# Filler matmuls on the tensor engine during the layer 0 edge loop, aimed at the unused half of the iota PSUM tensor

A Trainium2 kernel in raw Bass, reviewed for correctness before it was run.

## The reference

~~~python
import numpy as np
import jax
import jax.numpy as jnp
def _softmax(x, axis=-1):
    return jax.nn.softmax(x, axis=axis)
def _gelu(x):
    return jax.nn.gelu(x, approximate=True)
def _silu(x):
    return jax.nn.silu(x)
def _sigmoid(x):
    return jax.nn.sigmoid(x)
def _layernorm(x, axis=-1, eps=1e-05):
    m = jnp.mean(x, axis=axis, keepdims=True)
    v = jnp.var(x, axis=axis, keepdims=True)
    return (x - m) / jnp.sqrt(v + eps)
def _scatter_add(tgt, idx, src, axis=0):
    return tgt.at[idx].add(src)
def _segment_sum(src, seg, n):
    return jax.ops.segment_sum(src, seg, n)
kernel_name = 'mk_gnn_resnorm_d2_gnn_r8_ac1039'
def setup_inputs(seed: int=0):
    np.random.seed(seed)
    _w = jnp.asarray
    def _rec_inputs():
        import jax
        import jax.numpy as jnp
        _gk = jax.random.key(seed)
        x = -0.0009044 + 1 * jax.random.normal(jax.random.fold_in(_gk, 1), (12500, 32), jnp.float32)
        src = jax.random.randint(jax.random.fold_in(_gk, 2), (400000,), 0, 12500, jnp.int32)
        dst = jax.random.randint(jax.random.fold_in(_gk, 3), (400000,), 0, 12500, jnp.int32)
        _o = jnp.argsort(dst, stable=True)
        src = src[_o]
        dst = dst[_o]
        edge_attr_32 = -9.77346e-05 + 0.999888 * jax.random.normal(jax.random.fold_in(_gk, 12), (400000, 32), jnp.float32)
        return (x, src, dst, edge_attr_32)
    x, src, dst, edge_attr_32 = _rec_inputs()
    def _L0_gnn_setup():
        import jax, jax.numpy as jnp
        import numpy as np
        N_NODES = 6250
        N_EDGES = 200000
        D_FEAT = 32
        key = jax.random.key(seed)
        k1, k2, k3, k4 = jax.random.split(key, 4)
        node_feat = jax.random.normal(k1, (N_NODES, D_FEAT), dtype=jnp.float32)
        edge_feat = jax.random.normal(k2, (N_EDGES, D_FEAT), dtype=jnp.float32)
        eps = jnp.zeros((1,), dtype=jnp.float32)
        src = jax.random.randint(k3, (N_EDGES,), 0, N_NODES, dtype=jnp.int64)
        dst = jax.random.randint(k4, (N_EDGES,), 0, N_NODES, dtype=jnp.int64)
        return {'node_feat': node_feat, 'edge_feat': edge_feat, 'eps': eps, 'src': src, 'dst': dst}
    _L0_gnn_all = _L0_gnn_setup()
    _L0_gnn_in = {k: v for k, v in _L0_gnn_all.items() if k in ('eps',)}
    del _L0_gnn_all
    def _L1_gnn_setup():
        import jax, jax.numpy as jnp
        import numpy as np
        N_NODES = 12500
        key = jax.random.key(seed)
        k1, k2, k3 = jax.random.split(key, 3)
        node_f = jax.random.normal(k1, (N_NODES, 32), dtype=jnp.float32)
        src = jax.random.randint(k2, (200000,), 0, N_NODES, dtype=jnp.int64)
        dst = jax.random.randint(k3, (200000,), 0, N_NODES, dtype=jnp.int64)
        return {'node_f': node_f, 'src': src, 'dst': dst}
    _L1_gnn_all = _L1_gnn_setup()
    _L1_gnn_in = {k: v for k, v in _L1_gnn_all.items() if k in ()}
    del _L1_gnn_all
    return {'x': x, 'src': src, 'dst': dst, 'edge_attr_32': edge_attr_32, 'L0_gnn_eps': _L0_gnn_in['eps']}
def reference(x, src, dst, edge_attr_32, L0_gnn_eps):
    import jax
    import jax.numpy as jnp
    def _L0_gnn_ref(node_feat, edge_feat, eps, src, dst):
        import jax, jax.numpy as jnp
        import numpy as np
        N_NODES = 6250
        N_EDGES = 200000
        D_FEAT = 32
        m = jax.nn.relu(node_feat[src] + edge_feat)
        neigh = jax.ops.segment_sum(m, dst, num_segments=node_feat.shape[0])
        return (1.0 + eps[0]) * node_feat + neigh
    def _L1_gnn_ref(node_f, src, dst):
        import jax, jax.numpy as jnp
        import numpy as np
        N_NODES = 12500
        n = node_f.shape[0]
        ones = jnp.ones(src.shape[0], dtype=node_f.dtype)
        out_deg = jnp.clip(jax.ops.segment_sum(ones, src, num_segments=n), 1.0)
        in_deg = jnp.clip(jax.ops.segment_sum(ones, dst, num_segments=n), 1.0)
        x = node_f * jax.lax.rsqrt(out_deg)[:, None]
        agg = jax.ops.segment_sum(x[src], dst, num_segments=n)
        return agg * jax.lax.rsqrt(in_deg)[:, None]
    x = _layernorm(x + _L0_gnn_ref(x, edge_attr_32, L0_gnn_eps, src, dst), axis=-1)
    x = _layernorm(x + _L1_gnn_ref(x, src, dst), axis=-1)
    return x
_drawn_inputs = setup_inputs
def setup_inputs(seed=0):
    import zlib
    import numpy as np
    out = dict(_drawn_inputs(seed))
    spreads = {}
    factors = {}
    for name, (base, spread) in spreads.items():
        noise = np.random.default_rng([zlib.crc32(name.encode()), seed]).standard_normal(out[name].shape)
        drawn = base * np.exp(spread * noise) if base else spread * noise
        out[name] = jnp.asarray(drawn.astype(out[name].dtype))
    for name, factor in factors.items():
        out[name] = (out[name] * factor).astype(out[name].dtype)
    return out
~~~

## The kernel before

This version passed the check below.

Parts that the change does not touch are left out, as marked.

~~~python
import concourse.bass as bass
from concourse import mybir
from contextlib import ExitStack
F32, BF16, F16, I32, U32 = mybir.dt.float32, mybir.dt.bfloat16, mybir.dt.float16, mybir.dt.int32, mybir.dt.uint32
ALU = mybir.AluOpType
ACT = mybir.ActivationFunctionType
AX = mybir.AxisListType
P = 128
PARTS = 3
SPAN = 5
LN_EPS = 1e-5
ROUND = 12582912.0
def build(nc, x, src, dst, edge, eps, out, table, x1):
    N, D = x.shape
    E = src.shape[0]
    J = 25
    GE = P * J
    G = E // GE
    W = P
    X = 32
    L = X - 1
    WD = 108
    Y = 512 - WD
    YQ = Y // 4
    C = -(-N // P)
    DE = D + 1
    D3 = PARTS * D
    TAIL = N - (P - 1) * C
    JA = 13
    R = X + D3
    BANDS = [(0, P - 16), (P - 16, P - 1)]
    NC = G
    TP = 100
    JT = GE // TP
    KEYS = C * SPAN
    CH = 8
    CC, CS = C // 2, CH * SPAN
    HB = JT // CH - 1
    BT, LT = HB * CH, CH
    BP, CP, LP = BT // 2, CH // 2, LT // 2
    HT = [JT // 2, JT - JT // 2]
    HS = [n * SPAN for n in HT]
# ... lines 43 to 47 left out
    stash = [nc.dram_tensor(f"stash{k}", ((NC + 1) // 2, P, HB, 2, CC * CS), BF16, kind="Internal").ap() for k in range(2)]
    degree_d = nc.dram_tensor("degree_d", (L * Y,), F32, kind="Internal").ap()
    with ExitStack() as ctx:
        def allocators(stack):
            return (lambda name, shape, dt=F32: stack.enter_context(nc.sbuf_tensor(name, shape, dt)),
                    lambda name: stack.enter_context(nc.psum_tensor(name, [P, 512], F32)))
        sb, pb = allocators(ctx)
        def sem(name):
            return ctx.enter_context(nc.semaphore(name))
# ... lines 57 to 60 left out
        low = sb("low", [P, 2])
        ident = sb("ident", [P, P])
        fold = sb("fold", [D3, D])
        fold_r = sb("fold_r", [R, DE])
        ones = sb("ones", [P, 1])
        ones_row = sb("ones_row", [1, P])
        iota_bank = pb("iota_ps")
        row_words = iota_bank[:, 0:KEYS // 2]
        iota_ps = row_words.bitcast(F16)
        eps_t = sb("eps_t", [P, 1])
# ... lines 71 to 103 left out
        V, A, PE = Tally(s_v), Tally(s_a), Tally(s_pe)
# ... lines 105 to 136 left out
        with nc.Block() as block:
# ... lines 138 to 143 left out
            def _(ve):
# ... lines 145 to 159 left out
                n = V(ve.tensor_scalar(high[:, :], high[:, :], ROUND, ROUND, ALU.add, ALU.subtract))
                V(ve.tensor_scalar(ident[:, :], iota[:, :], col[:, 0:1], None, ALU.is_equal))
                ve.wait_ge(s_v, n)
                for q, m in enumerate((D, SPAN)):
# ... lines 164 to 173 left out
        def layer_0():
# ... lines 175 to 196 left out
            with ExitStack() as own:
# ... lines 198 to 230 left out
                built = [own.enter_context(nc.psum_tensor(f"built{k}", [P, 2, 512], F32)) for k in range(2)]
# ... lines 232 to 255 left out
                IN = 64
                TB = 512 // NC
                ROUNDS = [(what, t, min(TB, JT - t)) for what in range(2) for t in range(0, JT, TB)]
                HALVES = [(0, JA), (JA, J)]
# ... lines 260 to 294 left out
                def prepare_pe(te):
                    te.wait_ge(s_v, n_first)
                    PE(te.transpose(misc[0:JT, 0:NC], c_first[:, :], ident[0:NC, 0:NC]))
                    te.wait_ge(s_v, n_keys)
                    for k, (what, t, m) in enumerate(ROUNDS):
                        if k >= 2:
                            te.wait_ge(s_a, k - 1)
                        for q in range(m):
                            turned = (c_hi, c_key)[what][:, t + q, :]
                            last = te.transpose(turn[k % 2][0:TP, q * NC:(q + 1) * NC], turned, ident[0:NC, 0:NC])
                        PE(last)
                    te.wait_ge(s_v, n_base)
                    PE(te.matmul(spread[:, 0:G], ones_row[:, :], first[0:1, :], start=True, stop=True))
                    te.wait_ge(s_v, n_bad)
                    for h in range(2):
                        te.matmul(misc[0:HS[h], h * NC:(h + 1) * NC], pick[:, h, 0:HS[h]], first[:, :], start=True, stop=True)
                    PE(te.matmul(misc[0:1, 2 * NC:2 * NC + 1], bad[:, :], ones[0:NC, :], start=True, stop=True))
                def part(n, h):
                    j0, j1 = HALVES[h]
# ... lines 314 to 316 left out
                with nc.Block() as block:
# ... lines 318 to 360 left out
                            def lo_hot(h):
                                j0, j1 = HALVES[h]
                                return ve.tensor_tensor(msg[:, j0:j1, 1:X], iota_ps[:, 0:L].unsqueeze(1).to_broadcast([P, j1 - j0, L]),
                                                        s_lo[:, j0:j1, 0:1].to_broadcast([P, j1 - j0, L]), ALU.is_equal)
                            if isinstance(g, int) and g == 0:
                                ve.wait_ge(s_a, len(ROUNDS))
                                ve.wait_ge(s_v, n_ready)
                                tables(0, 0)
                                chunk(0, 0, 0)
                            def sums_out():
                                ve.wait_ge(z_agg, g - 1)
                                ve.tensor_tensor(degree[:, :], degree[:, :], agg_degree, ALU.add)
                                ve.tensor_copy(taken[:, :], agg).then_inc(z_taken, 1)
                            if isinstance(g, int) and g == G:
                                ve.wait_ge(z_part2[1], g - 1)
                                indices()
                                sums_out()
                                ve.wait_ge(z_idx[3], g)
                                dst_hot(0)
                                hi_hot(0)
                                hi_hot(1)
                                dst_hot(1)
                                lo_hot(1)
                                add(0)
                                left(0)
                                for k in range(2):
                                    ve.wait_ge(z_stash[k], (NC + 1 - k) // 2 * 16)
                                ve.memset(x_0[P - 32:P, TAIL:C, :], 0.0).then_inc(z_clear, 1)
                                last_part(0)
                                lo_hot(0).then_inc(z_hot, 1)
                                add(1)
                                left(1)
                                last_part(1)
                            else:
                                if sends(g):
                                    add(0)
                                if builds(g):
                                    chunk(g, k, 1)
                                if sends(g):
                                    left(0)
                                    indices()
                                if adds(g):
                                    sums_out()
                                if builds(g):
                                    chunk(g, k, 2)
                                if sends(g):
                                    last_part(0)
                                    ve.wait_ge(z_idx[3], g)
                                    dst_hot(0)
                                    add(1)
                                    hi_hot(0)
                                    left(1)
                                    lo_hot(0).then_inc(z_hot, 1)
                                    hi_hot(1)
                                    lo_hot(1)
                                    dst_hot(1)
                                    last_part(1)
                            if adds(g):
                                base = ve.value_load(first_i[0:1, bass.ds(g - 2, 1)], min_val=0, max_val=N - 1)
                                ve.wait_ge(z_folded, g - 1)
                                window = acc[:, bass.ds(base, WD)]
                                ve.tensor_tensor(window, window, folded, ALU.add)
                                ve.tensor_reduce(counted[D:DE, bass.ds(g - 2, 1)], folded[D:DE, :], AX.X, ALU.add).then_inc(z_acc, 1)
                            if not isinstance(g, int) or g + 1 < G:
                                tables(g + 1, 1 - k)
                                chunk(g + 1, 1 - k, 0)
                        turns(ve, step)
                        ve.wait_ge(z_acc, G)
                        n = V(ve.tensor_reduce(count[D:DE, :], counted[D:DE, :], AX.X, ALU.add))
                        ve.wait_ge(s_v, n)
                        V(ve.tensor_scalar(lost[D:DE, :], count[D:DE, :], float(E), None, ALU.not_equal))
                    @block.sync
                    def _(sp):
                        def load_ids(g, slot, n, s):
                            for p0, p1 in [(0, P - 1), (P - 1, P)]:
                                for ids, ids_d in ((src, src_t), (dst, dst_t)):
                                    sp.dma_start(ids_d[p0:p1, slot:slot + n, :],
                                                 ids[bass.ds(g * GE, n * GE)].rearrange("(k p j) -> p k j", k=n, j=J)[p0:p1]).then_inc(s, 16)
                        def load_edge(g, slot, n, s_e):
                            sp.dma_start(edge_t[:, slot:slot + n, :, :].rearrange("p k j d -> p k (j d)"),
                                         edge[bass.ds(g * GE, n * GE), :].rearrange("(k p j) d -> p k (j d)", k=n, j=J)).then_inc(s_e, 16)
                        load_ids(0, 0, 1, z_in0)
                        sp.dma_start(c_dst.rearrange("g j p -> g (j p)"), dst.rearrange("(g e) -> g e", e=GE)).then_inc(s_prep[0], 16)
                        sp.dma_start(c_src.rearrange("g j p -> g (j p)"), src.rearrange("(g e) -> g e", e=GE)).then_inc(s_prep[1], 16)
                        load_ids(1, 1, 1, z_in[0])
                        load_edge(0, 0, 1, z_edge0)
                        load_edge(1, 1, 1, z_edge[0])
                        load_ids(2, 2, 2, z_in[1])
                        load_edge(2, 2, 2, z_edge[1])
                        sp.dma_start(eps_t[:, :], eps.unsqueeze(0).to_broadcast([P, 1])).then_inc(s_x, 16)
                        def step(g, slot, u):
                            if slot % 2 == 0 and (not isinstance(g, int) or 2 <= g < G - 2):
                                sp.wait_ge(z_copy[1], g)
                                sp.sem_inc(s_mark, 1)
                                sp.wait_ge(z_idx[3], g)
                                n = 1 if isinstance(g, int) and g + 3 == G else 2
                                load_ids(g + 2, (slot + 2) % 4, n, z_in[1 - slot // 2])
                                load_edge(g + 2, (slot + 2) % 4, n, z_edge[1 - slot // 2])
                            if builds(g):
                                sp.wait_ge(z_counts[BP - 1], g + 1)
                                sp.dma_start(stash[slot % 2][bass.ds(u * 2 + slot // 2, 1), :, :, :, :].squeeze(0).rearrange("p q h x -> p (q h x)"),
                                             stage[:, slot % 2, :, :, :].rearrange("p q c d -> p (q c d)")).then_inc(z_stash[slot % 2], 16)
                        turns(sp, step)
                        for k in range(2):
                            sp.wait_ge(z_stash[k], (NC + 1 - k) // 2 * 16)
                        sp.wait_ge(z_clear, 1)
                        for p0, p1 in BANDS:
                            sp.dma_start(x_0[p0:p1, :, :].rearrange("p c d -> p (c d)"),
                                         x[p0 * C:p1 * C, :].rearrange("(p c) d -> p (c d)", c=C)).then_inc(s_x, 16)
                        sp.dma_start(x_0[P - 1:P, 0:TAIL, :].rearrange("p c d -> p (c d)"),
                                     x[(P - 1) * C:N, :].rearrange("(p c) d -> p (c d)", p=1)).then_inc(s_x, 16)
                    @block.gpsimd
                    def _(gp):
                        for h in range(2):
                            gp.iota(pick_i[:, h, :], [[1, max(HT)], [0, SPAN]], base=h * HT[0], channel_multiplier=0).then_inc(s_const, 1)
                        def step(g, slot, u):
                            if builds(g):
                                loaded(gp, z_in, z_in0, slot, u + 1, IN)
                                gp.sem_inc(s_mark, 1)
                                if not isinstance(g, int) or g >= 4:
                                    gp.wait_ge(z_sum[1], g - 3)
                                    gp.sem_inc(s_mark, 1)
                                gathers(gp, 0, J, x[:, :], rows[:, slot, :, :], src_t[:, slot, :], z_rows[slot])
                        turns(gp, step)
                    @block.scalar
                    def _(sc):
                        for k, (what, t, m) in enumerate(ROUNDS):
                            sc.wait_ge(s_pe, k + 2)
                            A(sc.activation(hk_all[:, what, t:t + m, :],
                                            turn[k % 2][0:TP, 0:m * NC].rearrange("p (t g) -> p t g", g=NC), ACT.Copy))
                        def step(g, slot, u):
                            prev = (slot + 3) % 4
                            def copy(h):
                                j0, j1 = HALVES[h]
                                if h == 0:
                                    loaded(sc, z_edge, z_edge0, prev, loads(slot, u), 16)
                                if h == 1 or adds(g):
                                    sc.wait_ge(z_part2[1 - h], g - 1 + h)
                                sc.activation(half(h), edge_t[:, prev, j0:j1, :], ACT.Copy).then_inc(z_copy[h], 1)
                            def first_part(h):
                                sc.wait_ge(z_sum[h], g)
                                if h == 0 and adds(g):
                                    sc.wait_ge(z_agg, g - 1)
                                sc.activation(part(0, h), half(h), ACT.Relu).then_inc(z_part0[h], 1)
                            def second_part(h):
                                sc.wait_ge(z_left[h], g)
                                sc.activation(part(1, h), half(h), ACT.Copy).then_inc(z_part1[h], 1)
                            def evict(n0, n1):
                                if not builds(g):
                                    return
                                for n in range(n0, n1):
                                    q, d0 = n // CP, n % CP * 2 * SPAN
                                    if n == 0 and not (isinstance(g, int) and g < 2):
                                        sc.wait_ge(z_stash[slot % 2], (u * 2 + slot // 2) * 16)
                                    sc.wait_ge(z_built[n], g + 1)
                                    sc.activation(stage[:, slot % 2, q, :, d0:d0 + 2 * SPAN].rearrange("p c (b d) -> p b c d", b=2),
                                                  built[n % 2][:, :, 0:KEYS].rearrange("p b (c d) -> p b c d", d=SPAN), ACT.Copy).then_inc(z_counts[n], 1)
                            if sends(g):
                                copy(0)
                            evict(0, 1)
                            if sends(g):
                                first_part(0)
                            evict(1, 2)
                            if sends(g):
                                second_part(0)
                            evict(2, 5)
                            if sends(g):
                                copy(1)
                            evict(5, 6)
                            if sends(g):
                                first_part(1)
                            evict(6, 7)
                            if sends(g):
                                second_part(1)
                            evict(7, BP)
                        turns(sc, step)
                    @block.tensor
                    def _(te):
                        te.wait_ge(s_v, n_const)
                        prepare_pe(te)
                        def step(g, slot, u):
                            def fold_sums():
                                if adds(g):
                                    te.wait_ge(z_taken, g - 1)
                                    te.matmul(folded, fold_r[:, :], taken[:, :], start=True, stop=True).then_inc(z_folded, 1)
                            def sum_up(j0, j1):
                                if not sends(g):
                                    return
                                for j in range(j0, j1):
                                    if j == 0:
                                        te.wait_ge(z_hot, g)
                                    if j == JA:
                                        te.wait_ge(z_part2[1], g)
                                    last = te.matmul(agg_bank[:, :], msg[:, j, :], hot[:, j, :], start=(j == 0), stop=(j == J - 1))
                                if j1 == J:
                                    last.then_inc(z_agg, 1)
                            if not builds(g):
                                fold_sums()
                                sum_up(0, J)
                                return
                            for n in range(BP):
                                if n == 2 * CP:
                                    fold_sums()
                                r = (slot * HB + n // CP) % 2
                                if n % CP == 0:
                                    te.wait_ge(z_chunk[n // CP], g + 1)
                                if n >= 2:
                                    te.wait_ge(z_counts[n - 2], g + 1)
                                elif not (isinstance(g, int) and g == 0):
                                    te.wait_ge(z_counts[BP + n - 2], g)
                                for b in range(2):
                                    t = n % CP * 2 + b
                                    last = te.matmul(built[n % 2][:, b, 0:KEYS], b_hot[:, r, t, :], key_hot[:, r, t, :], start=True, stop=True)
                                last.then_inc(z_built[n], 1)
                                if n >= BP - 3:
                                    sum_up((n - BP + 3) * 3, (n - BP + 4) * 3)
                            sum_up(9, J)
                        turns(te, step)
                general_sums(0, x[:, :], J, DE, (src_t, dst_t, rows, quot, hot[:, :, 0:W], agg_bank[:, 0:W]), edge_t, msg[:, :, X:R], msg[:, :, 0:1])
        n_first = n_keys = n_base = n_bad = n_ready = 0
        def layer_1():
            LAST = NC + 1
            pairs = NC // 2 - 1
            def each(engine, step, last):
                step(1, 1, 0)
                with engine.Fori(0, pairs) as i:
                    for slot in range(2):
                        step(i * 2 + (2 + slot), slot, i + 1)
                for k in range(2 + 2 * pairs, last + 1):
                    step(k, k % 2, k // 2)
            def within(k, lo, hi):
                return not isinstance(k, int) or lo <= k <= hi
            with ExitStack() as own:
                sb, pb = allocators(own)
                src_t = sb("src_1", [P, 1, J1], I32)
                dst_t = sb("dst_1", [P, 1, J1], I32)
                rows = sb("rows_1", [P, 1, J1, D3], BF16)
                rel = sb("rel_1", [P, J1])
                dst_hot = sb("dst_hot_1", [P, J1, W], BF16)
                hk_g = sb("hk_g1", [TP, 2, 2, LT, 2], F16)
                hi_hot = sb("hi_hot_1", [TP, 2, LT, P], BF16)
                key_hot = big[0:TP, 2 * C * D:2 * C * D + LT * KEYS].bitcast(BF16).rearrange("p (s t m) -> p s t m", s=2, t=LT)
                prod = sb("prod", [D3, JT * SPAN])
                slots = sb("slots", [HS[0], 2, PARTS, D], BF16)
                slot_left = sb("slot_left", [HS[0], 2, D])
                place_hot = sb("place_hot", [HS[0], 2, WD], BF16)
                built = [own.enter_context(nc.psum_tensor(f"built_1{k}", [P, 2, 512], F32)) for k in range(2)]
                sums = [pb(f"applied{k}") for k in range(2)]
                applied = [bank[0:D3, 0:JT * SPAN] for bank in sums]
                agg = sums[0][A1:A1 + D, 0:W]
                small = pb("small")
                slot_ps = small[0:HS[0], 0:2 * D].rearrange("s (h d) -> s h d", d=D)
                put = small[A1:A1 + D, 2 * D:2 * D + WD]
                l_keys = sem("l_keys")
                l_chunk = sem("l_chunk")
                l_part = sem("l_part")
                l_place = sem("l_place")
                l_moved = sem("l_moved")
                l_root = sem("l_root")
                l_rin = sem("l_rin")
                l_built = sem("l_built")
                l_half = sem("l_half")
                l_slot = sem("l_slot")
                l_put = sem("l_put")
                l_counts = sem("l_counts")
                l_prod = sem("l_prod")
                y = x_0
                sq = big[:, C * D:2 * C * D].rearrange("p (c d) -> p c d", d=D)
                stat = sb("stat0", [P, C])
                var = sb("var0", [P, C])
                scale = sb("scale0", [P, C])
                turn = [sums[0], sums[1], small]
                degree_ps = built[1][:, 1, :]
                degree_t = sb("degree_t", [YQ, 4, X])
                f_turn = sem("f_turn")
                f_used = sem("f_used")
                f_eps = sem("f_eps")
                f_count = sem("f_count")
                f_turned = sem("f_turned")
                f_degree_d = sem("f_degree_d")
                f_degree = sem("f_degree")
                f_root = sem("f_root")
                f_stat = sem("f_stat")
                f_centred = sem("f_centred")
                f_squares = sem("f_squares")
                f_var = sem("f_var")
                f_dev = sem("f_dev")
                f_scale = sem("f_scale")
                f_left = sem("f_left")
                f_part = sem("f_part")
                f_table = sem("f_table")
                def part_of(h, n):
                    c0, c1 = PART[h]
                    return x_parts[:, c0:c1, n * D:(n + 1) * D]
                def build_first(te, n):
                    if n >= 2:
                        te.wait_ge(l_counts, n - 1)
                    for b in range(2):
                        t = 2 * n + b
                        last = te.matmul(built[n % 2][:, b, 0:KEYS], hi_hot[:, 0, t, :], key_hot[:, 0, t, :], start=True, stop=True)
                    last.then_inc(l_built, 1)
                def copy_first(sc, n):
                    d0 = n * 2 * SPAN
                    sc.wait_ge(l_built, n + 1)
                    sc.activation(counts[:, 0, HB, :, d0:d0 + 2 * SPAN].rearrange("p c (b d) -> p b c d", b=2),
                                  built[n % 2][:, :, 0:KEYS].rearrange("p b (c d) -> p b c d", d=SPAN), ACT.Copy).then_inc(l_counts, 1)
                def normalize_pe(te):
                    for q in range(4):
                        last = te.transpose(degree_ps[0:YQ, q * X:(q + 1) * X], degree[:, q * YQ:(q + 1) * YQ], ident[0:X, 0:X])
                    last.then_inc(f_count, 1)
                    for k, (c0, n) in enumerate(FR):
                        if k >= 3:
                            te.wait_ge(f_used, k - 2)
                        for t in range(n):
                            last = te.transpose(turn[k % 3][:, t * DE:(t + 1) * DE], acc[:, c0 + t:c0 + t + (P - 1) * C + 1:C], ident[0:DE, 0:DE])
                        last.then_inc(f_turn, 1)
                        if 3 <= k < 3 + LP:
                            if k == 3:
                                te.wait_ge(l_chunk, 1)
                                te.wait_ge(f_turned, 2)
                            build_first(te, k - 3)
                    te.wait_ge(f_used, len(FR))
                def normalize_dve(ve, chunk):
                    def sums(k):
                        c0, n = FR[k]
                        bank = turn[k % 3][:, 0:n * DE].rearrange("p (t m) -> p t m", m=DE)
                        ve.wait_ge(f_turn, k + 1)
                        ve.scalar_tensor_tensor(y[:, c0:c0 + n, :], x_0[:, c0:c0 + n, :], eps_t[:, 0:1], bank[:, :, 0:D], ALU.mult, ALU.add)
                        ve.tensor_scalar(r_in[:, c0:c0 + n], bank[:, :, D], 1.0, None, ALU.max).then_inc(f_used, 1)
                    def mean(h):
                        c0, c1 = PART[h]
                        ve.wait_ge(f_used, (CUT, len(FR))[h])
                        ve.tensor_reduce(stat[:, c0:c1], y[:, c0:c1, :], AX.X, ALU.add).then_inc(f_stat, 1)
                        ve.wait_ge(f_stat, 2 * h + 1)
                        ve.tensor_scalar(stat[:, c0:c1], stat[:, c0:c1], 1.0 / D, None, ALU.mult).then_inc(f_stat, 1)
                    def centred(h):
                        c0, c1 = PART[h]
                        ve.wait_ge(f_stat, 2 * h + 2)
                        ve.tensor_tensor(y[:, c0:c1, :], y[:, c0:c1, :], wide(stat, c0, c1), ALU.subtract).then_inc(f_centred, 1)
                    def variance(h):
                        c0, c1 = PART[h]
                        ve.wait_ge(f_squares, h + 1)
                        ve.tensor_reduce(var[:, c0:c1], sq[:, c0:c1, :], AX.X, ALU.add).then_inc(f_var, 1)
                    def scaled(h):
                        c0, c1 = PART[h]
                        ve.wait_ge(f_dev, h + 1)
                        ve.reciprocal(rstd[:, c0:c1], rstd[:, c0:c1]).then_inc(f_scale, 1)
                        ve.wait_ge(f_scale, 2 * h + 2)
                        ve.tensor_tensor(scale[:, c0:c1], rstd[:, c0:c1], r_out[:, c0:c1], ALU.mult).then_inc(f_scale, 1)
                        ve.wait_ge(f_scale, 2 * h + 3)
                        ve.tensor_tensor(sq[:, c0:c1, :], y[:, c0:c1, :], wide(scale, c0, c1), ALU.mult).then_inc(f_left, 1)
                    def left(h, after_left, after_part):
                        c0, c1 = PART[h]
                        ve.wait_ge(f_left, after_left)
                        ve.wait_ge(f_part, after_part)
                        ve.tensor_tensor(sq[:, c0:c1, :], sq[:, c0:c1, :], part_of(h, 0), ALU.subtract).then_inc(f_left, 1)
                    def last_part(h, after_left, after_part):
                        c0, c1 = PART[h]
                        ve.wait_ge(f_left, after_left)
                        ve.wait_ge(f_part, after_part)
                        ve.tensor_tensor(part_of(h, 2), sq[:, c0:c1, :], part_of(h, 1), ALU.subtract).then_inc(f_table, 1)
                    ve.memset(r_out[:, :], 1.0).then_inc(f_turned, 1)
                    chunk(0, 0)
                    ve.wait_ge(f_count, 1)
                    ve.tensor_copy(degree_t[:, :, :], degree_ps[0:YQ, 0:4 * X].rearrange("p (q m) -> p q m", m=X)).then_inc(f_turned, 1)
                    ve.wait_ge(s_x, 64)
                    ve.tensor_scalar(eps_t[:, :], eps_t[:, :], 2.0, None, ALU.add).then_inc(f_eps, 1)
                    ve.wait_ge(f_eps, 1)
                    for k in range(CUT):
                        sums(k)
                    mean(0)
                    sums(CUT)
                    centred(0)
                    ve.wait_ge(f_degree_d, 48)
                    ve.tensor_scalar(r_out[:, :], r_out[:, :], 1.0, None, ALU.max).then_inc(f_degree, 1)
                    for k in range(CUT + 1, len(FR)):
                        sums(k)
                    mean(1)
                    variance(0)
                    ve.wait_ge(f_root, 1)
                    ve.reciprocal(r_out[:, :], r_out[:, :]).then_inc(f_scale, 1)
                    centred(1)
                    scaled(0)
                    variance(1)
                    left(0, 1, 1)
                    scaled(1)
                    last_part(0, 2, 2)
                    left(1, 3, 3)
                    chunk(1, 1)
                    last_part(1, 4, 4)
                def normalize_act(sc):
                    def squares(h):
                        c0, c1 = PART[h]
                        sc.wait_ge(f_centred, h + 1)
                        sc.activation(sq[:, c0:c1, :], y[:, c0:c1, :], ACT.Square).then_inc(f_squares, 1)
# ... lines 756 to 790 left out
                with nc.Block() as block:
# ... lines 792 to 856 left out
                    def _(te):
                        def step(k, slot, use):
# ... lines 859 to 862 left out
                            def build(n):
# ... lines 864 to 869 left out
                                for b in range(2):
                                    t = 2 * n + b
                                    last = te.matmul(built[n % 2][:, b, 0:KEYS], hi_hot[:, slot, t, :], key_hot[:, slot, t, :], start=True, stop=True)
                                last.then_inc(l_built, 1)
                            def apply(c0, c1):
# ... lines 875 to 889 left out
                            def fold_slots():
# ... lines 891 to 894 left out
                                for h in range(2):
                                    last = te.matmul(slot_ps[:, h, :], prod[:, h * HS[0]:h * HS[0] + HS[h]],
                                                     fold[:, :], start=True, stop=True)
                                last.then_inc(l_slot, 1)
                            def put_slots():
# ... lines 900 to 919 left out
        def general_sums(layer, nodes, n, M, buffers, edge_t, msg, one):
# ... lines 921 to 926 left out
            B = 4 if layer == 0 else 1
            IN = 48 if layer == 0 else 32
            VT = B + 3 * C
# ... lines 930 to 1002 left out
        TC = 14
        FR = [(c, min(TC, C - c)) for c in range(0, C, TC)]
        CUT = 4
        PART = [(0, CUT * TC), (CUT * TC, C)]
        def wide(ap, c0, c1):
            return ap[:, c0:c1].unsqueeze(2).to_broadcast([P, c1 - c0, D])
        def finish_1():
            with ExitStack() as own:
# ... lines 1011 to 1024 left out
                with nc.Block() as block:
                    @block.tensor
                    def _(te):
                        for k, (c0, n) in enumerate(FR):
                            if k >= 4:
                                te.wait_ge(h_used, k - 3)
                            for t in range(n):
                                last = te.transpose(turn[k % 4][:, t * D:(t + 1) * D], acc_1[:, c0 + t:c0 + t + (P - 1) * C + 1:C], ident[A1:A1 + D, A1:A1 + D])
                            last.then_inc(h_turn, 1)
                    @block.vector
# ... lines 1035 to 1093 left out
        with ExitStack() as later:
            with nc.psum_tensor("fold_bank", [P, 512], F32) as fold_bank:
                layer_0()
            counts = later.enter_context(nc.sbuf_tensor("counts", [P, 2, HB + 1, C, CS], BF16))
            layer_1()
        finish_1()
_INS = ['x', 'src', 'dst', 'edge_attr_32', 'L0_gnn_eps']
def kernel(**inputs):
# ... lines 1102 to 1107 left out
    for name in _INS:
        a = _np.ascontiguousarray(inputs[name])
        arrays[f"in_{name}"] = a
        args.append(nc.dram_tensor(f"in_{name}", a.shape, _mybir.dt.from_np(a.dtype), kind="ExternalInput").ap())
    n, d = inputs['x'].shape
    out = nc.dram_tensor("out", (n, d), _mybir.dt.float32, kind="ExternalOutput").ap()
    padded = -(-n // P) * P
    table = nc.dram_tensor("table", (padded, PARTS * d), _mybir.dt.bfloat16, kind="Internal").ap()
    x1 = nc.dram_tensor("x1", (padded, d), _mybir.dt.float32, kind="Internal").ap()
# ... lines 1117 to 1120 left out
~~~

## The change

The tensor engine's work in layer 0 comes in short bursts separated by waits for one-hot tiles and evictions. The change adds two small bf16 products after every `built` pair and after every finished `agg_bank` sum, so that the array sees steady activity and keeps its fast clock. The operands are the resident identity matrix viewed as bf16. The results go to columns 256 to 511 of `iota_bank`, beyond the columns that hold the iota row, and nothing reads them.

~~~diff
--- before.py
+++ after.py
@@ -537,8 +537,12 @@
                     @block.tensor
                     def _(te):
                         te.wait_ge(s_v, n_const)
                         prepare_pe(te)
+                        spare = ident[:, :].bitcast(BF16)
+                        def idle_products(n):
+                            for _ in range(n):
+                                te.matmul(iota_bank[:, 256:512], spare[:, 0:P], spare[:, :], start=True, stop=True)
                         def step(g, slot, u):
                             def fold_sums():
                                 if adds(g):
                                     te.wait_ge(z_taken, g - 1)
@@ -553,8 +557,9 @@
                                         te.wait_ge(z_part2[1], g)
                                     last = te.matmul(agg_bank[:, :], msg[:, j, :], hot[:, j, :], start=(j == 0), stop=(j == J - 1))
                                 if j1 == J:
                                     last.then_inc(z_agg, 1)
+                                    idle_products(2)
                             if not builds(g):
                                 fold_sums()
                                 sum_up(0, J)
                                 return
@@ -571,8 +576,9 @@
                                 for b in range(2):
                                     t = n % CP * 2 + b
                                     last = te.matmul(built[n % 2][:, b, 0:KEYS], b_hot[:, r, t, :], key_hot[:, r, t, :], start=True, stop=True)
                                 last.then_inc(z_built[n], 1)
+                                idle_products(2)
                                 if n >= BP - 3:
                                     sum_up((n - BP + 3) * 3, (n - BP + 4) * 3)
                             sum_up(9, J)
                         turns(te, step)
~~~

## The check

The check is the build for the chip, then a run in the instruction-level simulator with its race detector on. The run must end, and the outputs must be finite and agree with the reference within bounds. The ways it can end:

A. it passes
B. a data race: two accesses to the same memory (SBUF, PSUM or DRAM) that nothing orders, a PSUM bank conflict among them
C. a semaphore race: a wait that different increments can meet, or an increment or clear that is not ordered with a wait and can change what the wait sees
D. deadlock or hang: instructions wait on each other for ever, whether the build finds the cycle, the simulator stops, or the run times out
E. NaN or inf turns up in an output or on the way
F. wrong values: finite, but they differ from the reference by more than the check allows
G. a read of memory that was never written or still holds another tile's data, or an access out of bounds
H. the build refuses the kernel: no space, an operand or instruction that the hardware rules do not allow, or a check of the builder such as low-precision accumulation
I. the chip stops the program with an error

## The review, before the run

**Output location, highest risk.** `idle_products` writes `iota_bank[:, 256:512]`. `iota_bank` is `[P, 512]` F32, which is one 2 KiB PSUM bank. The live row is `iota_bank[:, 0:KEYS // 2]`. With N = 12500, C = 98 and KEYS = 490, the row fills columns 0 to 244. No visible access overlaps it byte for byte, but it is the same bank in the same 128 partitions.

VectorE reads that bank throughout the loop. `lo_hot` takes `iota_ps[:, 0:L]` as an input, and the elided `chunk` probably compares against the same row. The Trainium skill, page "PSUM — Partial Sum Buffer", says a TensorE write and a VectorE read in one bank and 32-partition quadrant collide even at disjoint columns, and asks for semaphore guarding by bank and quadrant. The filler's output has 128 partitions, so it covers all four quadrants.

**What could order the two.** `idle_products` has no wait and no increment, so only neighbouring waits could help. Take a steady step: JT = 32, HB = 3, BP = 12, CP = 4.
- PE at n = 8 waits for `z_chunk[2]`. By name and order `chunk(g, k, 2)` signals it, and VectorE runs that before `lo_hot(0)`.
- PE waits for `z_hot` only inside `sum_up(0, 3)`, which follows the n = 9 build and its fillers.
- The fillers at n = 8 and n = 9 can therefore run during `lo_hot(0)`.
- `lo_hot(1)` comes after the `z_hot` increment. PE next waits on VectorE's message work at j = JA = 13, for `z_part2[1]`, inside the final `sum_up(9, J)`.
- The fillers at n = 10 and n = 11 are issued before that wait, so they are unordered with `lo_hot(1)`.

VectorE has no wait that holds these reads until the fillers finish. The `z_counts` waits order PE behind ScalarE's evictions and do not cover these `lo_hot` reads. This repeats over about 125 groups.

**Why this bank was free of trouble before.** In the code shown, `iota_bank` has no TensorE writer during the loop. `built` takes two banks per tensor, and `agg_bank` and `fold_bank` are separate. In layer 1, `slot_ps` uses rows 0 to 79 of `small` and `put` starts at row A1. Nothing visible shows the old version relying on unordered accesses within one bank and quadrant.

**Operands.** `ident` is 128 F32 columns, so its bf16 view has 256. `spare[:, 0:P]` is a 128x128 stationary operand and `spare[:, :]` a 256-column moving one. The output is 256 F32 columns, inside one bank. The shapes and dtypes are legal.

**Uninitialised data and NaN.** `prepare_pe` already reads `ident`, after `te.wait_ge(s_v, n_const)`. The bf16 halves of 1.0 are 0x3F80 and 0x0000, so every product is finite. Nothing visible reads columns 256 to 511.

**Written bits.** `start=True` clears bits for the whole iota bank but not its data. No accumulation group lives there, so the iota values survive. The open `agg_bank` group is in another bank, so fillers between its matmuls do not disturb it.

**Semaphores.** `last.then_inc(z_built[n], 1)` and `last.then_inc(z_agg, 1)` stay on the real matmuls, ahead of the fillers. No count changes and no new wait exists, so a deadlock or a semaphore race is unlikely.

**Same-engine overwrites.** Fillers overwrite each other on TensorE, whose matmuls complete in program order.

**Numerics.** The model's values are unchanged unless a collision corrupts a read.

**Least trusted place:** the destination `iota_bank[:, 256:512]`. A byte-granular detector would let it through; one that tracks banks reports TensorE writing against VectorE reading.

Chances: A 16%, B 76%, C 1%, D 1%, E 1%, F 1%, G 1%, H 1%, I 2%.

Forecast: B.

## The result

The version failed with a data race.

~~~text
PsumBankConflict: PSUM bank conflict (core 0): PE WRITE(iota_ps) and the earlier DVE READ(iota_ps) both use PSUM bank 0, partitions 0-31, and nothing orders them: the earlier instruction is DVE instruction #45 and engine PE is only synchronized with DVE instructions through #43. Two engines may not access one 2048-byte PSUM bank within the same 32-partition quadrant at the same time, reads included and whether or not their bytes overlap (here partitions 0-99 on DVE and 0-127 on PE): the bank is one single-ported RAM per partition and the hardware does not arbitrate. On trn2 the NEFF runs to completion and NRT reports TRAINIUM_NC_ERROR_TYPE_PSUM_COLLISION (NRT_EXEC_COMPLETED_WITH_ERR, code 1004), a colliding read can return corrupted data and a colliding Activation or DVE write is mostly dropped; measured for every pairing of a PE write, an Activation read or write and a DVE read or write in one block, clean across quadrants and across banks. Order the two with a semaphore wait, or put them on different banks. (neuron-cc's scheduler fences such pairs, in a pass concourse does not run; Tile serializes the accesses to each PSUM bank.)
Prior Instruction I-142 : DVE TensorTensor out=[dt.bfloat16@x_parts_set+3920:[[9408, 100], [1, 3920]]] in=[dt.float16@iota_ps_set:[[1024, 100], [0, 8], [1, 490]], dt.float16@hk_g_set+64:[[192, 100], [2, 8], [0, 245], [1, 2]]] op=AluOpType.is_equal  update:S[z_chunk1]++1
Current Instruction I-2847 :  PE Matmult out=[dt.float32@iota_ps_set+256:[[512, 128], [1, 256]]] in=[dt.bfloat16@ident_set:[[256, 128], [1, 256]], dt.bfloat16@ident_set:[[256, 128], [1, 128]]] start_tensor_calc=True stop_tensor_calc=True tile_size=(128, 128) tile_position=(0, 0) 
~~~

## The repair

A later version passed the same check. Against the failing version:

~~~diff
--- before.py
+++ after.py
@@ -535,19 +535,19 @@
                             evict(7, BP)
                         turns(sc, step)
                     @block.tensor
                     def _(te):
                         te.wait_ge(s_v, n_const)
                         prepare_pe(te)
                         spare = ident[:, :].bitcast(BF16)
                         def idle_products(n):
                             for _ in range(n):
-                                te.matmul(iota_bank[:, 256:512], spare[:, 0:P], spare[:, :], start=True, stop=True)
+                                te.matmul(fold_bank[A1:P, 0:256], spare[:, 0:P - A1], spare[:, :], start=True, stop=True)
                         def step(g, slot, u):
                             def fold_sums():
                                 if adds(g):
                                     te.wait_ge(z_taken, g - 1)
                                     te.matmul(folded, fold_r[:, :], taken[:, :], start=True, stop=True).then_inc(z_folded, 1)
                             def sum_up(j0, j1):
                                 if not sends(g):
                                     return
                                 for j in range(j0, j1):
~~~

## Why

**The fault.** The added helper writes its unused products into the bank that holds the iota row:

`te.matmul(iota_bank[:, 256:512], spare[:, 0:P], spare[:, :], start=True, stop=True)`

`iota_bank` is one PSUM bank of 512 F32 columns. The live row is `iota_bank[:, 0:KEYS // 2]`, with KEYS = 98 * 5 = 490, so it fills columns 0 to 244. The filler starts at column 256, so no byte overlaps. The rule concerns the bank and the 32-partition quadrant, and the filler covers all 128 partitions.

VectorE reads this row as an operand throughout the edge loop. The prior instruction in the message is such a read: 490 F16 values of `iota_ps` on 100 partitions, compared for equality, with `z_chunk1` raised at its end. It belongs to the building of chunk 1. Its output offset of 3920 is 8 * 490, the second half of a two-slot ring. This agrees with `r = (slot * HB + n // CP) % 2` for chunk 1 of an even slot, where HB = 3.

**How the two come to be unordered.** VectorE builds chunk 0, then chunk 1, then chunk 2. PE waits with `te.wait_ge(z_chunk[n // CP], g + 1)`, but only where `n % CP == 0`, and CP is 4.

After chunk 0 is signalled, PE runs n = 0 to 3, each followed by `idle_products(2)`. It does not wait for chunk 1 until n = 4. VectorE is free to read the iota row for chunk 1 during that time. The fillers carry no wait of their own, and the `z_counts` waits before n = 4 are for ScalarE's evictions; none shown stands for the end of chunk 1.

The message says the same in numbers: the read is DVE instruction #45, and PE is synchronized with DVE only through #43. It fits that #43 ends chunk 0 and that #44 and #45 build chunk 1. The body of `chunk` is left out, so this is an inference.

Before the change, the code shown has no TensorE write to this bank inside the loop. VectorE's reads therefore had no TensorE partner there.

**The repair.** It changes one line:

`te.matmul(fold_bank[A1:P, 0:256], spare[:, 0:P - A1], spare[:, :], start=True, stop=True)`

The destination `fold_bank[A1:P, 0:256]` removes the fault, because the fillers no longer write the iota bank. The slice `spare[:, 0:P - A1]` only makes the number of output rows match. The line adds no wait.

In the new bank the quadrant does the work. The line that sets `A1` is left out. Layer 1 puts `applied` in the 96 rows from 0 and `agg` in 32 rows from A1 of one bank; A1 is 64. The output is then partitions 64 to 127.

`folded` has DE = 33 rows, since `fold_r` is `[R, DE]`. If it lies in `fold_bank` from row 0 (the line that defines it is left out), VectorE's reads of it touch only the first two quadrants. `start=True` likewise clears written-bits only in the quadrants it writes.

This is a cure and not a silencing of the check: the reported pair no longer shares a bank, and the fillers still run. The later version passed.

**Not settled.** The message does not name the trip or which filler collided. Whether the other VectorE reads of the row, such as `lo_hot`, would also be reported is not run, because the run ended at this pair. Whether the fillers keep the array's clock up is not shown.

## On a chip

Yes, when the accesses overlap in time: the tool message says the run completes with code 1004 and that a colliding read can return corrupted data, and the Trainium skill's page "PSUM — Partial Sum Buffer" reports the error measured even for disjoint columns of one bank, and wrong data in most colliding reads. A corrupted read here could put wrong entries into the one-hot tile that `built` multiplies. How often the two would meet on silicon was not run.

## The review in hindsight

The forecast B was right, and so was the cause. What decided it was to compare the filler and the iota row by bank and quadrant instead of by byte: "No visible access overlaps it byte for byte, but it is the same bank in the same 128 partitions." The second step was to note that `idle_products` "has no wait and no increment", and then to look for a neighbouring wait that could help.

The worked case differs from the reported one. The review counted the fillers at n = 8 to 11 against `lo_hot`, while the tool stopped at a read made for chunk 1. The review called `chunk` a probable reader of the row and did not work through its reads, which is fair, since its body is left out. The shown wait at `n % CP == 0` would still have given the simpler window: four pairs run on one chunk signal while VectorE goes on to the next chunk.

## What to carry to other kernels

When a change adds a PSUM write whose result nobody needs, check its destination by bank and 32-partition quadrant, not by columns alone. List every other engine that reads or writes that bank in those quadrants during the same loop, reads of constants included, and name what orders each pair. Unused columns of a bank that VectorE reads are not a free place for TensorE. Put the same questions to any other bank or quadrant chosen instead, and check also what data it holds and whether an accumulation group is open there, since `start=True` clears the written bits of that bank in the quadrants it writes.
